# A change to a kernel

A Trainium2 kernel in Tile for eight cores. Each change is traced through the code before it is run; then its result is given, and at the end why.

## The inputs

From the reference program:

~~~python
kernel_name = 'mk_xattn_ffn_d1_seqx_r4_acd5a2'
~~~

The reference program's inputs, by name, type and shape, before any split over the cores:

~~~text
x: bfloat16 [16, 256, 256]
ctx_1024: bfloat16 [16, 256, 256]
L0_xattn_Wq: bfloat16 [256, 256]
L0_xattn_Wk: bfloat16 [256, 256]
L0_xattn_Wv: bfloat16 [256, 256]
L0_xattn_Wo: bfloat16 [256, 256]
L0_ffn_gate_w: bfloat16 [2, 256]
L0_ffn_w1: bfloat16 [2, 256, 1024]
L0_ffn_b1: bfloat16 [2, 1024]
L0_ffn_w2: bfloat16 [2, 1024, 256]
L0_ffn_b2: bfloat16 [2, 256]
L0_ffn_sw1: bfloat16 [256, 1024]
L0_ffn_sb1: bfloat16 [1024]
L0_ffn_sw2: bfloat16 [1024, 256]
L0_ffn_sb2: bfloat16 [256]
~~~

## The kernel

This version passes the check below.

~~~python
from contextlib import ExitStack
from concourse import mybir
from concourse.masks import make_identity
BF = mybir.dt.bfloat16
F32 = mybir.dt.float32
I32 = mybir.dt.int32
ALU = mybir.AluOpType
ACTF = mybir.ActivationFunctionType
AX = mybir.AxisListType
ET = mybir.EngineType
H = 16
SAFE = 80.0**2 / 16.0
def input_shard_spec():
    c = ("core_a", "core_b", "hbm")
    return {"x": (c, None, None), "ctx_1024": (c, None, None)}
def kernel(tc, ins, outs):
    nc = tc.nc
    x, ctx, out = ins["x"], ins["ctx_1024"], outs[0]
    Wq, Wk, Wv, Wo = (ins["L0_xattn_W" + c] for c in "qkvo")
    V = nc.vector
    S = nc.scalar
    P = nc.gpsimd
    T = nc.tensor
    with (
        tc.sbuf_pool(name="const", bufs=1) as cp,
        tc.sbuf_pool(name="work", bufs=2) as wp,
        tc.sbuf_pool(name="pt", bufs=6) as ptp,
        tc.psum_pool(name="ps", bufs=2) as ps,
        ExitStack() as phase,
    ):
        pools = {}
        xs = cp.tile([128, 2, 2, 256], BF, name="xs")
        cs = cp.tile([128, 2, 2, 256], BF, name="cs")
        wn = [cp.tile([128, 2, 256], BF, name=f"wn{i}") for i in range(4)]
        def ld(eng, dst, src):
            eng.dma_start(out=dst, in_=src)
        def wld(eng, i, w):
            ld(eng, wn[i][:], w.rearrange("(k p) d -> p k d", p=128))
        def xld(b):
            ld(nc.sync, xs[:, b], x[b].rearrange("(p s) d -> p s d", s=2))
        def cld(b):
            ld(nc.sync, cs[:, b], ctx[b].rearrange("(k p) d -> p k d", k=2))
        wld(nc.sync, 1, Wq)
        wld(nc.scalar, 0, Wk)
        xld(0)
        cld(0)
        xld(1)
        wld(nc.sync, 2, Wv)
        cld(1)
        wld(nc.sync, 3, Wo)
        rows = cp.tile([28, 128], BF, name="rows")
        b2 = cp.tile([3, 256], BF, name="b2")
        ld(nc.sync, rows[0:16, :], ins["L0_ffn_b1"].rearrange("e (j p) -> (e j) p", p=128))
        ld(nc.sync, rows[16:24, :], ins["L0_ffn_sb1"].rearrange("(j p) -> j p", p=128))
        ld(nc.sync, rows[24:28, :], ins["L0_ffn_gate_w"].rearrange("e (k p) -> (e k) p", p=128))
        ld(nc.sync, b2[0:2, :], ins["L0_ffn_b2"][:, :])
        ld(nc.sync, b2[2:3, :], ins["L0_ffn_sb2"].rearrange("(o d) -> o d", o=1))
        w1 = [cp.tile([128, 2, 1024], BF, name=f"w1_{e}") for e in range(3)]
        w2 = [cp.tile([128, 8, 256], BF, name=f"w2_{e}") for e in range(3)]
        for e in (2, 1, 0):
            src = ins["L0_ffn_sw1"] if e == 2 else ins["L0_ffn_w1"][e]
            ld(nc.sync, w1[e][:], src.rearrange("(k p) h -> p k h", p=128))
        for e in (2, 1, 0):
            src = ins["L0_ffn_sw2"] if e == 2 else ins["L0_ffn_w2"][e]
            ld(nc.sync, w2[e][:], src.rearrange("(j p) d -> p j d", p=128))
        ident = cp.tile([128, 128], BF, name="ident")
        warm = cp.tile([128, 256], BF, name="warm")
        mhalf = cp.tile([128, 2], F32, name="mhalf")
        mult = cp.tile([128, 1], F32, name="mult")
        ones = cp.tile([3, 128], BF, name="ones")
        vbd = [cp.tile([128, 2, H, 34], BF, name=f"vbd{b}") for b in range(2)]
        meo = cp.tile([128, 2], F32, name="meo")
        hind = cp.tile([128, 8], BF, name="hind")
        dia3 = cp.tile([128, 128], BF, name="dia3")
        hindw = cp.tile([128, 2, 8], BF, name="hindw")
        ones128 = cp.tile([128, 1], BF, name="ones128")
        wT = [cp.tile([128, 2, 256], BF, name=f"wT{i}") for i in range(4)]
        x1 = [cp.tile([128, 2, 256], F32, name=f"x1_{b}") for b in range(2)]
        x1b = [cp.tile([128, 2, 256], F32, name=f"x1b_{b}") for b in range(2)]
        ys = [[cp.tile([128, 256], BF, name=f"ys{b}{s}") for s in range(2)] for b in range(2)]
        every = [[cp.tile([128, 8, 256], BF, name=f"every{b}{s}") for s in range(2)] for b in range(2)]
        qT = [[cp.tile([128, 2, 256], BF, name=f"qT{b}{e}") for e in range(2)] for b in range(2)]
        kT = [[cp.tile([128, 2, 256], BF, name=f"kT{b}{e}") for e in range(2)] for b in range(2)]
        cT = [cp.tile([128, 2, 256], BF, name=f"cT{b}") for b in range(2)]
        xT = [cp.tile([128, 2, 256], BF, name=f"xT{b}") for b in range(2)]
        hT = [cp.tile([128, 24, 256], BF, name=f"hT{b}") for b in range(2)]
        ac = [cp.tile([128, 2, 4, 256], BF, name=f"ac{b}") for b in range(2)]
        bias = cp.tile([128, 28], F32, name="bias")
        gd = cp.tile([128, 2], F32, name="gd")
        gw = cp.tile([128, 2, 128], BF, name="gw")
        b2bc = cp.tile([128, 256], F32, name="b2bc")
        def mm(dt=F32):
            return ps.tile([128, 512 if dt == F32 else 1024], dt, tag="mm", name="mm")
        def pvt(dt=F32):
            return pools["sp"].tile([128, 512 if dt == F32 else 1024], dt, tag="pv", name="pv")
        def sct(dt=F32):
            return pools["at"].tile([128, 2, 512 if dt == F32 else 1024], dt, tag="sc", name="sc")
        def acopy(out, in_):
            S.activation(out=out, in_=in_, func=ACTF.Copy)
        def vcopy(out, in_):
            V.tensor_copy(out=out, in_=in_)
        def two(t):
            return t.rearrange("p (k f) -> p k f", k=2)
        def weight_T(i, copy, pt):
            pt = two(pt[:, 0:512])
            for ik in range(2):
                for ok in range(2):
                    T.transpose(pt[:, ik, ok * 128 : ok * 128 + 128], wn[i][:, ok, ik * 128 : ik * 128 + 128], ident[:])
            copy(out=wT[i][:], in_=pt)
        def token_T(src, o, copy, pt):
            pt = two(pt[:, 0:512])
            for k in range(2):
                for s in range(2):
                    T.transpose(pt[:, k, s * 128 : s * 128 + 128], src[:, s, k * 128 : k * 128 + 128], ident[:])
            copy(out=o[:], in_=pt)
        def ln_sums(src):
            st = wp.tile([128, 2, 6], F32, name="st")
            for s in range(2):
                V.bn_stats(out=st[:, s], in_=src[:, s])
            return st
        def ln_rstd(st):
            mv = wp.tile([128, 2, 2], F32, name="mv")
            rs = wp.tile([128, 2], F32, name="rs")
            for s in range(2):
                V.bn_aggr(out=mv[:, s], in_=st[:, s])
            V.tensor_scalar(out=rs[:], in0=mv[:, :, 1], scalar1=1e-5, scalar2=None, op0=ALU.add)
            P.tensor_tensor(out=rs[:], in0=rs[:], in1=mhalf[:], op=ALU.pow)
            return mv, rs
        def ln_stats(src):
            return ln_rstd(ln_sums(src))
        def ln_apply(src, mv, rs):
            xn = wp.tile([128, 2, 256], BF, name="xn")
            for s in range(2):
                V.tensor_scalar(
                    out=xn[:, s], in0=src[:, s], scalar1=mv[:, s, 0:1], scalar2=rs[:, s : s + 1],
                    op0=ALU.subtract, op1=ALU.mult,
                )
            return xn
        def proj_T(p, w, src, ot):
            for k in range(2):
                T.matmul(p, lhsT=wT[w][:, k, ot * 128 : ot * 128 + 128], rhs=src[:, k], start=k == 0, stop=k == 1)
        def k_odd(b, p, ot):
            S.activation(out=kT[b][1][:, ot], in_=p, func=ACTF.Copy, scale=meo[:, 1:2])
        def k_even(b, p, ot):
            S.activation(out=kT[b][0][:, ot], in_=p, func=ACTF.Copy, scale=meo[:, 0:1])
        def key_bounds(b, squares, pn):
            for ot in range(2):
                for s in range(2):
                    for i, sq in enumerate(squares[ot]):
                        T.matmul(
                            pn[:, ot, s], lhsT=sq[:, s * 128 : s * 128 + 128], rhs=hindw[:, ot],
                            start=i == 0, stop=i == len(squares[ot]) - 1,
                        )
            bad = cp.tile([128, 32], BF, name=f"bad{b}")
            V.tensor_scalar(
                out=bad[:], in0=pn.rearrange("p o s h -> p (o s h)"), scalar1=SAFE, scalar2=None, op0=ALU.is_gt
            )
            return bad
        def count_unsafe(b, bad, pf):
            T.matmul(pf[0:1, 0:32], lhsT=ones128[:], rhs=bad[:], start=True, stop=True)
            count = cp.tile([1, 1], I32, name=f"count{b}")
            with nc.allow_low_precision("whole numbers up to 128"):
                V.tensor_reduce(out=count[:], in_=pf[0:1, 0:32], axis=AX.X, op=ALU.max)
            return count
        def load_count(count):
            return nc.values_load(
                count[0:1, 0:1], engines=[ET.PE, ET.DVE], min_val=0, max_val=128,
                skip_runtime_bounds_check_because="a count of 128 tokens",
            )
        def values(b, p, copy):
            for s in range(2):
                for k in range(2):
                    T.matmul(p[:, s], lhsT=cT[b][:, k, s * 128 : s * 128 + 128], rhs=wT[2][:, k], start=k == 0, stop=k == 1)
            vs = wp.tile([128, 2, 256], BF, name="vs")
            copy(out=vs[:], in_=p)
            for c in range(2):
                pr_ = slice(64 * c, 64 * c + 64)
                P.tensor_copy(
                    out=vbd[b][pr_, :, :, 17 * c : 17 * c + 16], in_=vs[pr_].rearrange("p s (h d) -> p s h d", d=16)
                )
        def unit(n):
            return n // 4, n // 2 % 2, n % 2
        def qk(n, qs, ks):
            ot, e, w = unit(n)
            sc = sct()
            for kt in range(2):
                for i in range(2):
                    r = slice(32 * (2 * w + i), 32 * (2 * w + i) + 32)
                    T.matmul(
                        sc[:, i, kt * 256 : kt * 256 + 256],
                        lhsT=ks[e][r, ot, kt * 128 : kt * 128 + 128], rhs=qs[e][r, ot], start=True, stop=True,
                    )
            return sc
        def ex(sc, p, scale):
            S.activation(out=p[:].rearrange("p i k q -> p i (k q)"), in_=sc[:], func=ACTF.Exp, scale=scale)
        def ptile():
            return ptp.tile([128, 2, 2, 256], BF, name="p")
        def pv(b, n, pts, between):
            ot, e, _ = unit(n)
            o = sct() if (b, n) == (1, 6) else pools["pv"].tile([128, 2, 512], F32, name="o")
            for w in range(2):
                for i in range(2):
                    for s in range(2):
                        for kt in range(2):
                            f = 34 * (4 * i + 2 * s + kt)
                            T.matmul(
                                o[:, w, f : f + 34], lhsT=pts[w][:, i, kt, s * 128 : s * 128 + 128],
                                rhs=vbd[b][:, kt, 8 * ot + 4 * w + 2 * i + e], start=True, stop=True,
                            )
            between()
            ov = o[:, :, 0:272].rearrange("p w (i m f) -> p w i m f", i=2, f=17)
            rr = wp.tile([128, 2, 2, 8], F32, name="rr")
            V.reciprocal(
                out=rr[:].rearrange("p w i m -> p w (i m)"), in_=o[:, :, 0:272].rearrange("p w (n f) -> p w n f", f=17)[:, :, :, 16]
            )
            V.tensor_tensor(
                out=ac[b][:, :, :, 128 * ot : 128 * ot + 128].rearrange("p s c (w i e d) -> p e w i (s c) d", w=2, i=2, e=2)[:, e],
                in0=ov[:, :, :, :, 0:16],
                in1=rr[:].rearrange("p w i (m o) -> p w i m o", o=1).to_broadcast([128, 2, 2, 8, 16]),
                op=ALU.mult,
            )
        def shift_by_max(b):
            ind = cp.tile([128, 256], BF, name=f"ind{b}")
            mng = cp.tile([128, 2, 128], BF, name=f"mng{b}")
            rowc = cp.tile([128, 4], F32, name=f"rowc{b}")
            idc = ident[:].rearrange("p (g u d) -> p g u d", g=4, u=2)
            iv = ind[:].rearrange("p (c q) -> p c q", c=4)
            for e in range(2):
                V.memset(ind[:], 0.0)
                for c in range(4):
                    V.tensor_reduce(out=rowc[:, c : c + 1], in_=idc[:, :, 1 - e, c], axis=AX.X, op=ALU.add)
                    V.tensor_scalar(out=iv[:, c], in0=iv[:, c], scalar1=rowc[:, c : c + 1], scalar2=None, op0=ALU.add)
                V.tensor_scalar(out=qT[b][e][:], in0=qT[b][e][:], scalar1=meo[:, e : e + 1], scalar2=None, op0=ALU.mult)
                for s in range(2):
                    for ot in range(2):
                        V.memset(mng[:, ot], 0.0)
                        for g in range(4):
                            r = slice(32 * g, 32 * g + 32)
                            pm = mm()
                            T.matmul(
                                pm[:, 0:256], lhsT=qT[b][e][r, ot, s * 128 : s * 128 + 128], rhs=kT[b][e][r, ot],
                                start=True, stop=True,
                            )
                            c0 = 32 * g + 16 * (1 - e)
                            V.tensor_reduce(
                                out=mng[:, ot, c0 : c0 + 4],
                                in_=pm[:, 0:256].rearrange("p (c q) -> p c q", c=4),
                                axis=AX.X, op=ALU.max, negate=True,
                            )
                    for ot in range(2):
                        pmt = mm(BF)
                        T.transpose(pmt[:, 0:128], mng[:, ot], ident[:])
                        qs = qT[b][e][:, ot, s * 128 : s * 128 + 128]
                        V.tensor_tensor(out=qs, in0=qs, in1=pmt[:, 0:128], op=ALU.add)
                for ot in range(2):
                    V.tensor_tensor(out=kT[b][e][:, ot], in0=kT[b][e][:, ot], in1=ind[:], op=ALU.add)
        def out_proj(b, aT, po):
            for s in range(2):
                for k in range(2):
                    T.matmul(po[:, s], lhsT=aT[:, k, s * 128 : s * 128 + 128], rhs=wT[3][:, k], start=k == 0, stop=False)
                T.matmul(po[:, s], lhsT=ident[:], rhs=xs[:, b, s], start=False, stop=True)
        def gate_split(xT):
            pg = mm()
            for k in range(2):
                T.matmul(pg[:, 0:256], lhsT=gw[:, k], rhs=xT[:, k], start=k == 0, stop=k == 1)
            xe = wp.tile([128, 2, 2, 256], BF, name="xe")
            for k in range(2):
                V.scalar_tensor_tensor(out=xe[:, 1, k], in0=pg[:, 0:256], scalar=0.0, in1=xT[:, k], op0=ALU.is_gt, op1=ALU.mult)
            P.tensor_tensor(out=xe[:, 0], in0=xT[:], in1=xe[:, 1], op=ALU.subtract)
            return [xe[:, 0], xe[:, 1], xT]
        JS = list(range(16, 24)) + list(range(8, 16)) + list(range(0, 8))
        def hidden(b, j, xx, ph, on_act):
            e = j // 8
            for k in range(2):
                T.matmul(ph, lhsT=w1[e][:, k, (j % 8) * 128 : (j % 8) * 128 + 128], rhs=xx[:, k], start=k == 0, stop=k == 1)
            if on_act:
                S.activation(out=hT[b][:, j], in_=ph, func=ACTF.Relu, bias=bias[:, j : j + 1])
            else:
                V.tensor_scalar(out=hT[b][:, j], in0=ph, scalar1=bias[:, j : j + 1], scalar2=0.0, op0=ALU.add, op1=ALU.max)
        def late():
            return pools["ff"].tile([128, 512], F32, tag="late", name="late", bufs=2)[:, 0:256]
        def early():
            return pools["ff"].tile([128, 512], F32, tag="early", name="early", bufs=4)[:, 0:256]
        def hidden_n(b, n, xx):
            j = JS[n]
            ph = late() if (b or n > 6) and n % 3 == 0 else early()
            hidden(b, j, xx[j // 8], ph, n % 3 != 2 if b == 0 else n % 2 == 0)
        def ffn_out(b, s):
            py = late()
            for n, j in enumerate(JS):
                T.matmul(py, lhsT=hT[b][:, j, s * 128 : s * 128 + 128], rhs=w2[j // 8][:, j % 8], start=n == 0, stop=n == 23)
            V.tensor_tensor(out=ys[b][s][:], in0=py, in1=x1b[b][:, s], op=ALU.add)
        def after(b):
            st = {}
            def a0():
                st["aT"] = wp.tile([128, 2, 256], BF, name="aT")
                half(0, vcopy if b == 0 else acopy)
            def half(ot, copy=vcopy):
                pa = mm()[:, 0:256]
                for s in range(2):
                    for c in range(4):
                        T.matmul(
                            pa[:, s * 128 : s * 128 + 128], lhsT=ac[b][:, s, c, ot * 128 : ot * 128 + 128],
                            rhs=(dia3 if c == 3 else ident)[:], start=c == 0, stop=c == 3,
                        )
                copy(out=st["aT"][:, ot], in_=pa)
            def a1():
                half(1)
            def a2():
                st["po"] = two(mm()[:])
                out_proj(b, st["aT"], st["po"])
                st["sums"] = ln_sums(st["po"])
            def a3():
                st["ln"] = ln_rstd(st["sums"])
            def a4():
                st["xn"] = ln_apply(st["po"], *st["ln"])
            def a4b():
                acopy(x1[b][:], st["po"])
                P.tensor_tensor(
                    out=x1b[b][:], in0=x1[b][:],
                    in1=b2bc[:].rearrange("p (o d) -> p o d", o=1).to_broadcast([128, 2, 256]), op=ALU.add,
                )
            def a5():
                st["x2T"] = wp.tile([128, 2, 256], BF, name="x2T")
                token_T(st["xn"], st["x2T"], vcopy if b == 0 else acopy, mm(BF)[:])
            def a6():
                st["xx"] = gate_split(st["x2T"])
            return st, [a0, a1, a2, a3, a4, a4b, a5, a6]
        ev = [e[:] for es in every for e in es]
        with (
            tc.collective(replica_groups=[list(range(8))], shared_outs=ev, sems=4) as cc,
            tc.manual_schedule(engines={ET.PE, ET.Activation, ET.DVE, ET.Pool}),
        ):
            pools["at"] = phase.enter_context(tc.psum_pool(name="at", bufs=2))
            start = phase.enter_context(ExitStack())
            pools["sp"] = start.enter_context(tc.psum_pool(name="sp", bufs=2))
            V.memset(warm[:], 0.0)
            make_identity(nc, ident[:])
            P.memset(mhalf[:], -0.5)
            wps = sct()
            def pad(n):
                for _ in range(n):
                    T.matmul(wps[:, 0, 0:256], lhsT=warm[:, 0:128], rhs=warm[:], start=True, stop=True)
            pad(11)
            for r in range(4):
                V.memset(mult[32 * r : 32 * r + 32, :], float(r + 1))
            V.memset(ones[:], 1.0)
            V.memset(ones128[:], 1.0)
            V.memset(vbd[0][:], 0.0)
            for b in range(2):
                if b == 1:
                    P.memset(vbd[1][:], 0.0)
                for c in range(2):
                    (V if b == 0 else P).memset(vbd[b][64 * c : 64 * c + 64, :, :, 17 * c + 16 : 17 * c + 17], 1.0)
            idv = ident[:].rearrange("p (g e d) -> p e g d", g=4, e=2)
            for e in range(2):
                V.tensor_reduce(out=meo[:, e : e + 1], in_=idv[:, e], axis=AX.XY, op=ALU.add)
            with nc.allow_low_precision("sums of zeros and one 1"):
                V.tensor_reduce(out=hind[:], in_=ident[:].rearrange("p (h d) -> p h d", d=16), axis=AX.X, op=ALU.add)
            ln0 = ln_stats(xs[:, 0])
            weight_T(1, acopy, mm(BF)[:])
            weight_T(0, acopy, mm(BF)[:])
            token_T(cs[:, 0], cT[0], vcopy, pvt(BF)[:])
            gr = two(pvt()[:, 0:256])
            for ot in range(2):
                for k in range(2):
                    w = wT[1][:, k, ot * 128 : ot * 128 + 128]
                    T.matmul(gr[:, ot], lhsT=w, rhs=w, start=k == 0, stop=k == 1)
            sums1 = ln_sums(xs[:, 1])
            gab = cp.tile([128, 2, 128], BF, name="gab")
            S.activation(out=gab[:], in_=gr, func=ACTF.Abs)
            pad(1)
            pk = [mm(), mm()]
            k2 = [wp.tile([128, 256], BF, name="k2") for _ in range(2)]
            for ot in range(2):
                proj_T(pk[ot][:, 0:256], 0, cT[0], ot)
                S.activation(out=k2[ot][:], in_=pk[ot][:, 0:256], func=ACTF.Square)
            ph = pvt()[:, 0:16].rearrange("p (o h) -> p o h", o=2)
            for ot in range(2):
                T.matmul(ph[:, ot], lhsT=gab[:, ot], rhs=hind[:], start=True, stop=True)
            xn = ln_apply(xs[:, 0], *ln0)
            k_odd(0, pk[0][:, 0:256], 0)
            k_even(0, pk[0][:, 0:256], 0)
            hb = hind[:].rearrange("p (o h) -> p o h", o=1).to_broadcast([128, 2, 8])
            V.tensor_tensor(out=hindw[:], in0=ph, in1=hb, op=ALU.mult)
            ln1 = ln_rstd(sums1)
            k_odd(0, pk[1][:, 0:256], 1)
            k_even(0, pk[1][:, 0:256], 1)
            pad(2)
            x0p = pvt(BF)[:]
            token_T(xn, xT[0], lambda out, in_: None, x0p)
            bad0 = key_bounds(0, [[k2[0][:]], [k2[1][:]]], pvt()[:, 0:32].rearrange("p (o s h) -> p o s h", o=2, s=2))
            V.tensor_copy(out=xT[0][:], in_=two(x0p[:, 0:512]))
            pad(2)
            count0 = count_unsafe(0, bad0, pvt())
            xn1 = ln_apply(xs[:, 1], *ln1)
            pad(1)
            pq = pvt()[:, 0:256]
            proj_T(pq, 1, xT[0], 0)
            acopy(qT[0][0][:, 0], pq)
            pq = pvt()[:, 0:256]
            proj_T(pq, 1, xT[0], 1)
            acopy(qT[0][0][:, 1], pq)
            for ot in range(2):
                P.tensor_copy(out=qT[0][1][:, ot], in_=qT[0][0][:, ot])
            pad(3)
            start.close()
            pools["pv"] = phase.enter_context(tc.psum_pool(name="pv", bufs=1, reuse_waits="tile"))
            unsafe = load_count(count0)
            with tc.If(unsafe > 0):
                shift_by_max(0)
            pend = {}
            st = {}
            def start_unit(b, n):
                pend[b, n] = ptile()
                ex(qk(n, qT[b], kT[b]), pend[b, n], 0.25)
            def finish_pair(b, k, between=lambda: None):
                pv(b, 2 * k, [pend[b, 2 * k + w] for w in range(2)], between)
            def f_v0():
                values(0, two(mm()[:]), vcopy)
            def f_wv():
                weight_T(2, vcopy, mm(BF)[:])
            def f_c1():
                token_T(cs[:, 1], cT[1], vcopy, mm(BF)[:])
            def f_k1():
                pk = two(mm()[:])
                for ot in range(2):
                    proj_T(pk[:, ot], 0, cT[1], ot)
                k1 = wp.tile([128, 2, 256], BF, name="k1")
                vcopy(k1[:], pk)
                st["sq"] = wp.tile([128, 2, 256], BF, name="k21")
                V.tensor_tensor(out=st["sq"][:], in0=k1[:], in1=k1[:], op=ALU.mult)
                for e in range(2):
                    V.tensor_scalar(out=kT[1][e][:], in0=k1[:], scalar1=meo[:, e : e + 1], scalar2=None, op0=ALU.mult)
            def f_x1():
                token_T(xn1, xT[1], vcopy, mm(BF)[:])
            def f_q1():
                pq = two(mm()[:])
                for ot in range(2):
                    proj_T(pq[:, ot], 1, xT[1], ot)
                st["pq"] = pq
            def f_q1e():
                V.tensor_copy(out=qT[1][0][:], in_=st["pq"])
                P.tensor_copy(out=qT[1][1][:], in_=qT[1][0][:])
            def f_v1():
                values(1, two(mm()[:]), vcopy)
            def f_const():
                m = pools["pv"].tile([128, 2, 512], F32, name="o")[:, 0]
                T.matmul(m[:, 0:28], lhsT=rows[:], rhs=ident[0:28, 0:28], start=True, stop=True)
                T.matmul(m[:, 256:512], lhsT=ones[:], rhs=b2[:], start=True, stop=True)
                V.tensor_copy(out=bias[:], in_=m[:, 0:28])
                V.tensor_copy(out=b2bc[:], in_=m[:, 256:512])
                V.tensor_tensor(out=gd[:], in0=bias[:, 26:28], in1=bias[:, 24:26], op=ALU.subtract)
                P.tensor_copy(out=gw[:], in_=gd[:].rearrange("p (k o) -> p k o", o=1).to_broadcast([128, 2, 128]))
            def f_norm():
                pn = mm()[:, 0:32].rearrange("p (o s h) -> p o s h", o=2, s=2)
                st["bad1"] = key_bounds(1, [[st["sq"][:, ot]] for ot in range(2)], pn)
            def f_wo():
                weight_T(3, vcopy, mm(BF)[:])
            def f_flag():
                st["count1"] = count_unsafe(1, st["bad1"], mm())
            def f_if():
                with tc.If(load_count(st["count1"]) > 0):
                    shift_by_max(1)
            s0, steps0 = after(0)
            s1, steps1 = after(1)
            P.tensor_scalar(out=dia3[:], in0=ident[:], scalar1=mult[:], scalar2=None, op0=ALU.mult)
            def f_pad(n):
                p = mm()
                for _ in range(n):
                    T.matmul(p[:, 0:256], lhsT=warm[:, 0:128], rhs=warm[:], start=True, stop=True)
            def pair(b, k, between=lambda: None):
                return lambda: finish_pair(b, k, between)
            def fill(n):
                return lambda: f_pad(n)
            steps = (
                [f_wv, f_c1], [f_x1, f_v0, f_const], [f_k1], [f_q1, f_norm, f_q1e, pair(0, 0, f_flag)],
                [f_v1], [f_if, pair(0, 1)], [f_wo, fill(1)], [pair(0, 2)],
                [steps0[0]], [pair(0, 3)], [fill(2)], [steps0[1]],
                [pair(1, 0), steps0[2]], [pair(1, 1, steps0[3])], [fill(4), steps0[4]], [fill(5), steps0[6], pair(1, 2), steps1[0]],
            )
            for n, todo in enumerate(steps):
                start_unit(n // 8, n % 8)
                for f in todo:
                    f()
            steps0[7]()
            finish_pair(1, 3)
            phase.close()
            pools["ff"] = phase.enter_context(tc.psum_pool(name="ff", bufs=2, reuse_waits="tile"))
            late()
            def send(b, s):
                cc.remote_dma_broadcast_einops(every[b][s][:], ys[b][s][:], remote_sem=cc.sems[2 * b + s], repeat="R p f -> S p R f")
            n = 0
            for f, k in zip([steps0[5], steps1[1], steps1[2], steps1[3], steps1[4]], (6, 4, 4, 4, 6)):
                f()
                for _ in range(k):
                    hidden_n(0, n, s0["xx"])
                    n += 1
            ffn_out(0, 0)
            send(0, 0)
            steps1[5]()
            steps1[6]()
            ffn_out(0, 1)
            send(0, 1)
            steps1[7]()
            for n in range(24):
                hidden_n(1, n, s1["xx"])
            for s in range(2):
                ffn_out(1, s)
                send(1, s)
            for b in range(2):
                for s in range(2):
                    cc.wait_inc(cc.sems[2 * b + s], 16, acquire=[every[b][s][:]])
        ov = out.rearrange("(r b) (p s) d -> b s p r d", b=2, s=2)
        for b in range(2):
            for s in range(2):
                nc.sync.dma_start(out=ov[b, s], in_=every[b][s][:])
~~~

## The check

Each version is built for the chip and then run in the instruction-level simulator with its race detector on. The run must end, and the outputs must be finite and agree with the reference within bounds. A version can fail by a data race, a semaphore race, a deadlock, NaN or inf, wrong values, a read of memory that it has not written, or a refusal by the build. The simulator fills memory that was never written with NaN and refuses most reads of bytes that still belong to an earlier tile. Tile gives a tile its slot at its first write; tiles of one tag take their slots in the order in which the code first writes them, while other ready work may be reordered; a deadlock over slots is found when the kernel is built.

## Change 1, to the kernel above

~~~diff
--- before.py
+++ after.py
@@ -167,12 +167,13 @@
                 count[0:1, 0:1], engines=[ET.PE, ET.DVE], min_val=0, max_val=128,
                 skip_runtime_bounds_check_because="a count of 128 tokens",
             )
-        def values(b, p, copy):
+        def values_mm(b, p):
             for s in range(2):
                 for k in range(2):
                     T.matmul(p[:, s], lhsT=cT[b][:, k, s * 128 : s * 128 + 128], rhs=wT[2][:, k], start=k == 0, stop=k == 1)
+        def values(b, p):
             vs = wp.tile([128, 2, 256], BF, name="vs")
-            copy(out=vs[:], in_=p)
+            vcopy(vs[:], p)
             for c in range(2):
                 pr_ = slice(64 * c, 64 * c + 64)
                 P.tensor_copy(
@@ -277,16 +278,14 @@
                 S.activation(out=hT[b][:, j], in_=ph, func=ACTF.Relu, bias=bias[:, j : j + 1])
             else:
                 V.tensor_scalar(out=hT[b][:, j], in0=ph, scalar1=bias[:, j : j + 1], scalar2=0.0, op0=ALU.add, op1=ALU.max)
-        def late():
-            return pools["ff"].tile([128, 512], F32, tag="late", name="late", bufs=2)[:, 0:256]
-        def early():
-            return pools["ff"].tile([128, 512], F32, tag="early", name="early", bufs=4)[:, 0:256]
+        def ff(part):
+            return pools["ff"].tile([128, 512], F32, tag=f"ff{part}", name=f"ff{part}", bufs=2)[:, 0:256]
         def hidden_n(b, n, xx):
             j = JS[n]
-            ph = late() if (b or n > 6) and n % 3 == 0 else early()
+            ph = ff((0, 2, 1)[n % 3] if b or n > 6 else (0, 0, 2, 2, 0, 0, 2)[n])
             hidden(b, j, xx[j // 8], ph, n % 3 != 2 if b == 0 else n % 2 == 0)
         def ffn_out(b, s):
-            py = late()
+            py = ff(1)
             for n, j in enumerate(JS):
                 T.matmul(py, lhsT=hT[b][:, j, s * 128 : s * 128 + 128], rhs=w2[j // 8][:, j % 8], start=n == 0, stop=n == 23)
             V.tensor_tensor(out=ys[b][s][:], in0=py, in1=x1b[b][:, s], op=ALU.add)
@@ -384,8 +383,7 @@
             hb = hind[:].rearrange("p (o h) -> p o h", o=1).to_broadcast([128, 2, 8])
             V.tensor_tensor(out=hindw[:], in0=ph, in1=hb, op=ALU.mult)
             ln1 = ln_rstd(sums1)
-            k_odd(0, pk[1][:, 0:256], 1)
-            k_even(0, pk[1][:, 0:256], 1)
+            weight_T(2, acopy, sct(BF)[:, 0])
             pad(2)
             x0p = pvt(BF)[:]
             token_T(xn, xT[0], lambda out, in_: None, x0p)
@@ -393,7 +391,7 @@
             V.tensor_copy(out=xT[0][:], in_=two(x0p[:, 0:512]))
             pad(2)
             count0 = count_unsafe(0, bad0, pvt())
-            xn1 = ln_apply(xs[:, 1], *ln1)
+            V.tensor_scalar(out=kT[0][0][:, 1], in0=pk[1][:, 0:256], scalar1=meo[:, 0:1], scalar2=None, op0=ALU.mult)
             pad(1)
             pq = pvt()[:, 0:256]
             proj_T(pq, 1, xT[0], 0)
@@ -401,9 +399,11 @@
             pq = pvt()[:, 0:256]
             proj_T(pq, 1, xT[0], 1)
             acopy(qT[0][0][:, 1], pq)
+            k_odd(0, pk[1][:, 0:256], 1)
             for ot in range(2):
                 P.tensor_copy(out=qT[0][1][:, ot], in_=qT[0][0][:, ot])
-            pad(3)
+            v0p = two(sct()[:, 0])
+            values_mm(0, v0p)
             start.close()
             pools["pv"] = phase.enter_context(tc.psum_pool(name="pv", bufs=1, reuse_waits="tile"))
             unsafe = load_count(count0)
@@ -416,12 +416,10 @@
                 ex(qk(n, qT[b], kT[b]), pend[b, n], 0.25)
             def finish_pair(b, k, between=lambda: None):
                 pv(b, 2 * k, [pend[b, 2 * k + w] for w in range(2)], between)
-            def f_v0():
-                values(0, two(mm()[:]), vcopy)
-            def f_wv():
-                weight_T(2, vcopy, mm(BF)[:])
+            values(0, v0p)
             def f_c1():
                 token_T(cs[:, 1], cT[1], vcopy, mm(BF)[:])
+                st["xn1"] = ln_apply(xs[:, 1], *ln1)
             def f_k1():
                 pk = two(mm()[:])
                 for ot in range(2):
@@ -433,7 +431,7 @@
                 for e in range(2):
                     V.tensor_scalar(out=kT[1][e][:], in0=k1[:], scalar1=meo[:, e : e + 1], scalar2=None, op0=ALU.mult)
             def f_x1():
-                token_T(xn1, xT[1], vcopy, mm(BF)[:])
+                token_T(st["xn1"], xT[1], vcopy, mm(BF)[:])
             def f_q1():
                 pq = two(mm()[:])
                 for ot in range(2):
@@ -443,7 +441,9 @@
                 V.tensor_copy(out=qT[1][0][:], in_=st["pq"])
                 P.tensor_copy(out=qT[1][1][:], in_=qT[1][0][:])
             def f_v1():
-                values(1, two(mm()[:]), vcopy)
+                p = two(mm()[:])
+                values_mm(1, p)
+                values(1, p)
             def f_const():
                 m = pools["pv"].tile([128, 2, 512], F32, name="o")[:, 0]
                 T.matmul(m[:, 0:28], lhsT=rows[:], rhs=ident[0:28, 0:28], start=True, stop=True)
@@ -474,7 +474,7 @@
             def fill(n):
                 return lambda: f_pad(n)
             steps = (
-                [f_wv, f_c1], [f_x1, f_v0, f_const], [f_k1], [f_q1, f_norm, f_q1e, pair(0, 0, f_flag)],
+                [f_c1, f_const], [f_k1, f_x1], [f_q1], [f_norm, f_q1e, pair(0, 0, f_flag)],
                 [f_v1], [f_if, pair(0, 1)], [f_wo, fill(1)], [pair(0, 2)],
                 [steps0[0]], [pair(0, 3)], [fill(2)], [steps0[1]],
                 [pair(1, 0), steps0[2]], [pair(1, 1, steps0[3])], [fill(4), steps0[4]], [fill(5), steps0[6], pair(1, 2), steps1[0]],
@@ -487,7 +487,7 @@
             finish_pair(1, 3)
             phase.close()
             pools["ff"] = phase.enter_context(tc.psum_pool(name="ff", bufs=2, reuse_waits="tile"))
-            late()
+            ff(0), ff(1)
             def send(b, s):
                 cc.remote_dma_broadcast_einops(every[b][s][:], ys[b][s][:], remote_sem=cc.sems[2 * b + s], repeat="R p f -> S p R f")
             n = 0
~~~

### Trace

1. The hunks in order.
 - `values` splits into `values_mm` (PE, into a PSUM argument) and `values` (DVE copy to `vs`, Pool copies to `vbd`).
 - `late`/`early` (2+4 banks) become `ff(part)`: tags ff0, ff1, ff2, bufs=2 each; `hidden_n` and `ffn_out` choose the part.
 - In the start phase `k_odd`/`k_even` for ot=1 leave their place; `weight_T(2, acopy, sct(BF)[:, 0])` enters.
 - `xn1 = ln_apply(...)` is replaced by a DVE write of `kT[0][0][:, 1]` from `pk[1]`.
 - `k_odd(0, pk[1]..., 1)` moves after the q copies; `pad(3)` is replaced by `v0p = two(sct()[:, 0])` and `values_mm(0, v0p)`.
 - `f_v0`, `f_wv` go; `values(0, v0p)` is called before the steps; `ln_apply` for xn1 moves into `f_c1`; `f_x1` reads `st["xn1"]`; `f_v1` calls both halves.
 - `steps` is regrouped; `late()` becomes `ff(0), ff(1)`.

2. PSUM banks in the first phase: ps mm 2 banks; `at` sc 2 slots of [128,2,512] F32, 2 banks each, 4 banks; sp pv 2 banks. Total 8. Unchanged. `sct(BF)` is [128,2,1024] bf16, 4 KiB, the same size. `sct(BF)[:, 0]` is [128,1024] bf16; `weight_T` takes `pt[:, 0:512]` and `two` gives [128,2,256]. Four transposes lie in one bank, in bf16; fine. `sct()[:, 0]` is [128,512] F32 and `two` gives [128,2,256]; shape legal.

3. Slots of tag sc. First: `wps` (written by `pad(11)`), slot 0. Second: the wT2 tile, slot 1. Third: `v0p`, which needs a slot whose earlier tile is released. `wps` is last written by the `pad(1)` between the two q steps region: `pad(1)` stands before `pq = pvt()`, and `pad(3)` is removed. Does any `pad` follow `values_mm`? `f_pad` uses `mm()`, and no other `pad` remains. So `wps` has its last accessor before `v0p`, and slot 0 comes free. The next sc tile is unit 0's `qk`, which takes the slot that `v0p` left, free after the `acopy` of wT[2] and the last `pad` on `wps`; unit 1 needs a slot again, and `v0p`'s is free after `vcopy(vs[:], p)` in `values(0, v0p)`. That copy is issued before the steps loop on DVE, ahead of unit 1's matmuls. No circle from it.

4. Does `values(0, v0p)` sit after the `tc.If(unsafe > 0)`? Its hunk places it after `finish_pair`, past the If. v0p is held across the If. The If uses `mm()` only in `shift_by_max`, never sc. mm tiles at the If: the holder is `pk[1]`, last read by `k_odd(0, pk[1][:, 0:256], 1)` on ACT before the If; free by then. Engines PE and DVE read the count, and the block is a discrete unit; v0p's release comes later on DVE and nothing in the If waits for it.

5. mm tag in the start phase: weight_T(1), weight_T(0), pk[0], pk[1]. With two buffers, pk[0] and pk[1] take both after the weight copies. pk[1] now lives longer; does anything write an mm tile in between? `weight_T(2)` uses sct, the rest use `pvt`. Next mm is in the If or `f_c1`, after `k_odd`. No wait cycle.

6. pv tag (2 slots): token_T cs, `gr`, `ph`, x0p, key_bounds tile, count tile, pq, pq. x0p is written by token_T, then the key_bounds tile, then x0p is read by DVE, then the count tile. ph is read by `hindw` on DVE ahead. x0p takes gr's slot or ph's; key_bounds the other. The count tile needs the key_bounds tile's release: `bad0` on DVE precedes. The first pq needs x0p's release: the DVE copy is earlier. The second pq needs the count tile's read, DVE `tensor_reduce` in `count_unsafe`, earlier. Closed.

7. Engine order on ACT: k_odd 0, k_even 0, acopy wT[2] (needs the PE transposes), acopy q0, acopy q1, k_odd 1, exps. PE order: ph matmuls, weight_T(2) transposes, pad(2), token_T(xn). The weight_T(2) transposes need wn[2] by DMA and `ident`. The wn[2] DMA is on sync in queue behind xld(1); no dependency on engines. Closed; only delay.

8. `k2`, `pk[1]`: PE writes, ACT Square reads, DVE `tensor_scalar` reads, ACT `k_odd` reads. Do DVE and ACT touch the same bank together? The Trainium skill's PSUM page says reads from two engines in one bank × quadrant collide; the Tile pages say same-bank pairs of two engines within a tensor are serialised. The DVE read of `pk[1]` and ACT `k_odd` are the same tile, thus ordered. The output `kT[0][0][:, 1]` from DVE and `kT[0][1][:, 1]` from ACT are separate tiles.

9. Numerical identity: `k_even` was Copy with scale meo[:,0:1]; now a multiply by the same operand. Mask of 0/1. bf16 output. Equal. Does unit 0 read kT before it is written? Unit 0 has ot=0, e=0; all writes precede in code.

10. `f_c1` now: `token_T(cs[:,1], ...)`, then `ln_apply(xs[:,1], *ln1)`. ln1's `mv`, `rs` are wp tiles with bufs=2, tags mv/rs. Users: ln0 first, ln1 second; the third is in `a3` at steps index 13, after `f_c1` at index 0. xn tag: xn (0), xn1, then a4. `f_x1` in step 1 reads after `f_c1` in step 0. `st` here is the dict `st = {}` made before `start_unit`; `after` has its own. Good.

11. Steps order. Step 0: f_c1 then f_const. Step 1: f_k1 (cT[1] ready) and f_x1. Step 2: f_q1 reads xT[1]; `st["pq"]` is an mm tile held. Step 3: f_norm takes another mm, f_q1e reads pq, then pair(0,0,f_flag). f_norm's mm: mm tiles in order are c1, k1, x1, q1, norm, flag. q1 and norm hold the two slots; norm needs x1's slot, released by DVE vcopy. f_flag's mm takes norm's slot: the DVE write of `bad`, its last reader, precedes it. `bad` of norm is on DVE before f_q1e. Good. f_v1 in step 4 then.

12. Pool pv: 1 buffer of o [128,2,512] F32, 2 banks in the place of sp. f_const takes o first, then pair(0,0). f_const reads `rows`, `ident`, `b2`, `ones`; gw copies on Pool. pair(0,0) requires pend[0,0], pend[0,1] and vbd[0]: written by values(0) on Pool. Previously `f_v0` was in step 1; now earlier. The vbd[0] memsets are by DVE in the start; Pool later. pt bufs=6; pending before pair(0,0) finish: units 0..3, 4 tiles. Unit 4, 5 before pair(0,1): 6 minus the 2 freed. Unchanged.

13. wp `vs` tag: bufs 2, two users. `wT[2]` is written by ACT before `values_mm`; dependency tracked. cT[0] is written by vcopy early. `f_v1` has matmuls and copy together. ok.

14. sct for (b,n)==(1,6) in `pv`: sc order after. Total sc parity does not matter for tile-wise slot waits. Unit 15's sc and that o: ptile etc. unchanged.

15. `start.close()` then pv pool with `reuse_waits="tile"`: the pv tile waits for the sp tiles beneath. Last pq read by acopy on ACT. f_const writes after. Removed pad(3) was only on wps.

16. ff phase: tags ff0, ff1, ff2 with 2 banks each = 6; ps holds 2; total 8. The pool's former tags late 2 + early 4 = 6. `late()` without a write formerly reserved the tag order; `ff(0), ff(1)` declares ff0, ff1 in order, ff2 later. Tiles never written: the slot is given at first write, so these two hold nothing. In the passing code the same unwritten `late()` stood, and by the rule a never-written tile takes no slot.

17. `hidden_n` n=0..6 for b=0: parts 0,0,2,2,0,0,2; n=7: 7%3=1 → 2; n=8 → 1; n=9 → 0; n=23: 2 → 1. The tuple `(0,0,2,2,0,0,2)[n]` is evaluated only when b==0 and n≤6; in bounds. The readers are ACT when n%3≠2, otherwise DVE. Each tile's reader follows its matmuls at once, so slot waits go backwards only. Could n=4 (ff0) wait on n=0's ACT read? That is earlier. `ffn_out` py in ff1 needs n=20 and n=23's DVE reads; earlier on DVE. Between them `steps1[*]` use mm, whose releases are `vcopy`/`acopy`; unaffected. sum k = 6+4+4+4+6 = 24.

18. `ffn_out(0,1)` ff1, then b=1: n%3==0 → 0, etc. 24 tiles. `ffn_out(1,0)` after them. ff1's two slots: readers on DVE/ACT earlier. Fine. Accumulation groups: one per bank, as each tile is padded to a bank.

19. `v0p`: two groups (s=0,1) in one bank, start at each group; s=0 finishes with stop before s=1 begins, so the clearing of bits loses nothing. Same for the bias-less copy later. The data remain.

20. Weighing. `values(0, v0p)` sits at the level of the code after `finish_pair`; `values` and `vcopy` are defined. `copy` no longer used. Pool order: qT[0][1] copies, then vbd copies; the If writes qT[0][1] on DVE, ordered. The riskiest access is v0p held in an sc slot across the If and freed by `vcopy(vs[:], p)` before unit 1; that closes at step 3. The forecast is a pass.

Verdict before the run: it passes the check (chance of passing: 83 in 100).

### Result

The version passed the check.

## Why change 1 passed

A near version deadlocked:

~~~text
concourse.bass_interp.DeadlockException: Deadlock detected!
Tile mm_362 (needed by I-347, BassTileConditionalBlock from kernel.py::412) is waiting for a slot of tag 'mm' (without tag= or offset=, a tile's tag is its name) of pool 'ps' (bufs=2); only 1 of that tag's slots is held (by mm_334), but this control-flow block can't start until as many are free as its body uses.
If the tiles on a line above must be live at the same time, raise bufs= for their tag or give some of them another tag.
Core 0, ins I-504, InstTensorCopy from kernel.py::101 deadlocked waiting for instruction I-347, BassTileConditionalBlock from kernel.py::412 to start in instruction I-504
[cut]
~~~

From that version to this one:

~~~diff
--- before.py
+++ after.py
@@ -279,14 +279,12 @@
             else:
                 V.tensor_scalar(out=hT[b][:, j], in0=ph, scalar1=bias[:, j : j + 1], scalar2=0.0, op0=ALU.add, op1=ALU.max)
-        def late():
-            return pools["ff"].tile([128, 512], F32, tag="late", name="late", bufs=2)[:, 0:256]
-        def early():
-            return pools["ff"].tile([128, 512], F32, tag="early", name="early", bufs=4)[:, 0:256]
+        def ff(part):
+            return pools["ff"].tile([128, 512], F32, tag=f"ff{part}", name=f"ff{part}", bufs=2)[:, 0:256]
         def hidden_n(b, n, xx):
             j = JS[n]
-            ph = late() if (b or n > 6) and n % 3 == 0 else early()
+            ph = ff((0, 2, 1)[n % 3] if b or n > 6 else (0, 0, 2, 2, 0, 0, 2)[n])
             hidden(b, j, xx[j // 8], ph, n % 3 != 2 if b == 0 else n % 2 == 0)
         def ffn_out(b, s):
-            py = late()
+            py = ff(1)
             for n, j in enumerate(JS):
                 T.matmul(py, lhsT=hT[b][:, j, s * 128 : s * 128 + 128], rhs=w2[j // 8][:, j % 8], start=n == 0, stop=n == 23)
@@ -405,5 +403,5 @@
             for ot in range(2):
                 P.tensor_copy(out=qT[0][1][:, ot], in_=qT[0][0][:, ot])
-            v0p = two(mm()[:])
+            v0p = two(sct()[:, 0])
             values_mm(0, v0p)
             start.close()
@@ -490,5 +488,5 @@
             phase.close()
             pools["ff"] = phase.enter_context(tc.psum_pool(name="ff", bufs=2, reuse_waits="tile"))
-            late()
+            ff(0), ff(1)
             def send(b, s):
                 cc.remote_dma_broadcast_einops(every[b][s][:], ys[b][s][:], remote_sem=cc.sems[2 * b + s], repeat="R p f -> S p R f")
~~~

The easiest place to break was the PSUM tile that carries V for batch 0 across `with tc.If(unsafe > 0):`. `values_mm(0, v0p)` writes it before the block and `values(0, v0p)`, whose `vcopy(vs[:], p)` is its last reader, comes after it. The block's body, `shift_by_max(0)`, takes tiles of tag `mm`, through `pm = mm()` and `pmt = mm(BF)`.

The near version differed there by `v0p = two(mm()[:])`. Its message says that only 1 of the 2 `mm` slots is held, by `mm_334`, but the conditional block "can't start until as many are free as its body uses". A tensor copy, `I-504`, waits for block `I-347` to start. Counted in the near version, line 412 is `with tc.If(unsafe > 0):` and line 101 is the body of `vcopy`. The first such copy after the block is `vcopy(vs[:], p)` in `values(0, v0p)`, and `v0p` is the only `mm` tile written before the block and still read after it. The copy follows the block, the block wants both slots, and the slot is freed only by the copy.

`v0p = two(sct()[:, 0])` moves the held tile to tag `sc` of pool `at`, which the body never uses. At the block `pk[1]` has its last reader, `k_odd(0, pk[1][:, 0:256], 1)`, earlier in the code, so both `mm` slots can come free. The rule comes from the message.

On a chip. No chip run of this version is shown, and a pass in the simulator leaves that open.

The trace in hindsight. The forecast was right. Step 4 decided it: the tile is held across the If, "The If uses `mm()` only in `shift_by_max`, never sc". It did not state that the block needs every slot its body uses to be free at its start, which the message supplies.

Step 3 is false in saying that "`wps` is last written by the `pad(1)` between the two q steps region": that `pad(1)` stands before the first `pq = pvt()`, as the same step then says.

The pass agrees with step 16, which held that the unwritten `ff(0), ff(1)` take no slot.

To carry over. When a tile is made to live across a Tile `If`, check whether the block's body uses the same tag, since by the message the block cannot start until as many slots of that tag are free as the body uses.
